# A change to a kernel

A Trainium2 kernel in raw Bass. Each change is traced through the code before it is run; then its result is given, and at the end why.

## The inputs

The reference program's inputs, by name, type and shape:

~~~text
dense_ctx: float32 [2048, 16]
ids: int32 [2048, 39]
tbl_0: float32 [1000, 16]
tbl_1: float32 [125000, 16]
tbl_2: float32 [1250, 16]
tbl_3: float32 [12500, 16]
tbl_4: float32 [125000, 16]
tbl_5: float32 [1000, 16]
tbl_6: float32 [1000, 16]
tbl_7: float32 [125000, 16]
tbl_8: float32 [1250, 16]
tbl_9: float32 [1250, 16]
tbl_10: float32 [125000, 16]
tbl_11: float32 [125000, 16]
tbl_12: float32 [1000, 16]
tbl_13: float32 [12500, 16]
tbl_14: float32 [1250, 16]
tbl_15: float32 [12500, 16]
tbl_16: float32 [1000, 16]
tbl_17: float32 [1000, 16]
tbl_18: float32 [125000, 16]
tbl_19: float32 [1000, 16]
tbl_20: float32 [125000, 16]
tbl_21: float32 [1250, 16]
tbl_22: float32 [12500, 16]
tbl_23: float32 [1250, 16]
tbl_24: float32 [125000, 16]
tbl_25: float32 [1000, 16]
tbl_26: float32 [12500, 16]
tbl_27: float32 [12500, 16]
tbl_28: float32 [1000, 16]
tbl_29: float32 [12500, 16]
tbl_30: float32 [12500, 16]
tbl_31: float32 [1000, 16]
tbl_32: float32 [125000, 16]
tbl_33: float32 [125000, 16]
tbl_34: float32 [1000, 16]
tbl_35: float32 [12500, 16]
tbl_36: float32 [12500, 16]
tbl_37: float32 [12500, 16]
tbl_38: float32 [1000, 16]
W_top1: float32 [272, 512]
b_top1: float32 [512]
W_top2: float32 [512, 256]
b_top2: float32 [256]
W_top3: float32 [256, 1]
L0_rec_w0: float32 [39, 39, 128]
L0_rec_w1: float32 [39, 64, 128]
L0_rec_w2: float32 [39, 64, 128]
L0_rec_b0: float32 [128]
L0_rec_b1: float32 [128]
L0_rec_b2: float32 [128]
~~~

## The kernel

This version passes the check below.

~~~python
import numpy as np
import concourse.bass as bass
from concourse import mybir
from concourse.alu_op_type import AluOpType as ALU
from contextlib import ExitStack
BATCH, FIELDS, DIM = 2048, 39, 16
MAPS = 128
HALF = MAPS // 2
ROWS = 128
GROUPS = BATCH // ROWS
CHAN = DIM // 2
COLS = ROWS * CHAN
BANK = 512
CHUNKS = 2 * GROUPS
SHIFTS = FIELDS // 2 + 1
PER0 = 3
N0 = -(-SHIFTS // PER0)
N1 = -(-FIELDS // 2)
TILES = N1 + N0 + N1
SPLIT = 2 * FIELDS
TRIPLE = FIELDS * PER0
PERIODIC = N1 * MAPS
BACK = PERIODIC + TRIPLE + PER0 * (N0 - 1)
PICK_W = BACK + TRIPLE
D1, D2, D3, DENSE = 272, 512, 256, 16
PAIRED = range(0, N1)
SQUARED = range(N1, N1 + N0)
LAST = range(N1 + N0, TILES)
PLAN = "FVFVFVFFVFVFFVFVFVFVFVFFFVFVFVFVFVVFVFVVFVFVFVV"
NP, NH = 8, 3
LATE = 2
LZ = 4
LAG = 2
SUB = 3
AHEAD = 4
LOW_ROWS_AT, COPY_ROWS_AT = 42, 40
KEEP_AT = 14
TURN_AT, THRICE_AT = 3, 9
OFFSET = 12
def layer_of(j):
    return 1 if j in PAIRED else 0 if j in SQUARED else 2
def rows_of(j):
    if j in SQUARED:
        u = j - N1
        return FIELDS * min(PER0, SHIFTS - PER0 * u)
    t = j if j in PAIRED else j - N1 - N0
    return HALF * min(2, FIELDS - 2 * t)
def stacked(j):
    return PLAN[j] == "V" and rows_of(j) == HALF
def rank(j, kinds):
    return sum(PLAN[i] in kinds for i in range(j))
def slot(j, kinds, ring):
    short = -rank(TILES, kinds) % ring
    whole = rank(TILES, kinds) - short * (ring - 1)
    assert whole >= 0
    r = rank(j, kinds)
    return r % ring if r < whole else (r - whole) % (ring - 1)
def earlier(j, kinds, ring):
    for back, upto in ((0, j), (1, TILES)):
        for i in reversed(range(upto)):
            if PLAN[i] in kinds and slot(i, kinds, ring) == slot(j, kinds, ring):
                return back, i
class Turn:
    def __init__(self, loop, plus):
        self.loop, self.plus = loop, plus
        self.fixed, self.odd = loop is None, plus % 2
    def shift(self, n):
        return Turn(self.loop, self.plus + n)
    def number(self):
        return self.plus
    def real(self):
        return not self.fixed or 0 <= self.plus < CHUNKS
    def count(self, per, plus):
        return self.linear(2 * per, per * self.plus + plus)
    def group(self, per, plus):
        return self.linear(per, per * (self.plus // 2) + plus)
    def linear(self, per, plus):
        return plus if self.fixed else self.loop * per + plus
def turns(engine, emit, loops=GROUPS - 1):
    for j in range(TILES):
        emit(Turn(None, -1), j)
    for p in range(2 * TILES + OFFSET):
        emit(Turn(None, p // TILES), p % TILES)
    with engine.Fori(1, loops) as g:
        for p in range(OFFSET, OFFSET + 2 * TILES):
            emit(Turn(g, p // TILES), p % TILES)
    for p in range(2 * loops * TILES + OFFSET, CHUNKS * TILES + OFFSET):
        emit(Turn(None, p // TILES), p % TILES)
def build(nc, a, out):
    f32, f32r, i32 = mybir.dt.float32, mybir.dt.float32r, mybir.dt.int32
    ACT, AX = mybir.ActivationFunctionType, mybir.AxisListType
    ALL = "FV"
    plan_f, plan_r = PLAN.count("F"), PLAN.count("V")
    kept = nc.dram_tensor("features", (GROUPS, 128, 2 * ROWS), f32, kind="Internal").ap()
    ctx = ExitStack()
    with ctx:
        def sb(name, shape, dt=f32):
            return ctx.enter_context(nc.sbuf_tensor(name, shape, dt))
        def ps(name, banks):
            return ctx.enter_context(nc.psum_tensor(name, [128, banks * BANK], f32))
        def sem(name):
            return ctx.enter_context(nc.semaphore(name))
        spread = sb("spread", [128, N1, COLS])
        w_plain = sb("w_plain", [128, plan_f, MAPS])
        w_high = sb("w_high", [128, plan_r, MAPS], f32r)
        w_low = sb("w_low", [128, plan_r, MAPS], f32r)
        pick = sb("pick", [SPLIT, PICK_W], f32r)
        ident_r = sb("ident_r", [128, 128], f32r)
        bias = sb("bias", [128, 3])
        mark = sb("mark", [128, 2])
        rows_id = sb("rows_id", [ROWS, FIELDS], i32)
        landed = sb("landed", [ROWS, FIELDS, DIM])
        rows_split = sb("rows_split", [ROWS, DIM, SPLIT], f32r)
        x_split = sb("x_split", [SPLIT, COLS], f32r)
        x_thrice = sb("x_thrice", [TRIPLE, COLS])
        maps1 = sb("maps1", [128, COLS])
        maps2 = sb("maps2", [128, COLS])
        direct01 = sb("direct01", [128, COLS])
        direct2 = sb("direct2", [128, COLS])
        sums = sb("sums", [128, 2, 2, ROWS])
        feat = sb("feat", [128, 2, ROWS])
        with nc.sbuf_tensor("low", [128, NP, COLS], f32r) as low:
            pass
        prod = sb("prod", [128, NP, COLS])
        high = sb("high", [128, NH, COLS], f32r)
        zacc = [ps("zacc_a", 2), ps("zacc_b", 2)]
        sides = [ps("side_a", 2), ps("side_b", 2)]
        s_const = sem("s_const")
        s_wload12 = sem("s_wload12")
        s_wload = sem("s_wload")
        s_zero = sem("s_zero")
        s_pick = sem("s_pick")
        s_prep = sem("s_prep")
        s_fold = sem("s_fold")
        s_ids = sem("s_ids")
        s_mark = sem("s_mark")
        s_gather = sem("s_gather")
        s_rowh = sem("s_rowh")
        s_rows = sem("s_rows")
        s_side = sem("s_side")
        s_x = sem("s_x")
        s_thrice = sem("s_thrice")
        s_spread = sem("s_spread")
        s_prod = sem("s_prod")
        s_square = sem("s_square")
        s_round = sem("s_round")
        s_lowv = sem("s_lowv")
        s_mm = sem("s_mm")
        s_z0 = sem("s_z0")
        s_z1 = sem("s_z1")
        s_z2 = sem("s_z2")
        s_sum01 = sem("s_sum01")
        s_sum2 = sem("s_sum2")
        s_feat = sem("s_feat")
        s_kept = sem("s_kept")
        s_feats = [sem(f"s_feats{n}") for n in range(4)]
        s_mlp = sem("s_mlp")
        s_dense = sem("s_dense")
        s_dense_c = sem("s_dense_c")
        s_h = sem("s_h")
        s_hc = sem("s_hc")
        s_out = sem("s_out")
        def n_kind(turn, j, kinds):
            at_start = sum(PLAN[i] in kinds for i in SQUARED)
            if turn.fixed and turn.number() < 0:
                return rank(j, kinds) - rank(N1, kinds)
            if turn.fixed and turn.number() == CHUNKS - 1 and j in LAST:
                return turn.count(rank(TILES, kinds), rank(j, kinds))
            return turn.count(rank(TILES, kinds), at_start + rank(j, kinds))
        def n_tile(turn, j, plus=0):
            if turn.fixed and turn.number() < 0:
                return j - N1 + plus
            missing = N0 - LATE if turn.fixed and turn.number() == CHUNKS - 1 and j in LAST else 0
            return turn.count(TILES, N0 + LATE + j - missing + plus)
        def n_late(turn, j):
            return n_tile(turn, j, LATE)
        def tail(of):
            split = [j for j in of if PLAN[j] == "V"]
            return split[-1] if split and split[-1] + LATE >= of[-1] else None
        def n_whole(turn, of):
            end = tail(of)
            extra = 1 + (0 if end is None else end + LATE - of[-1])
            return n_tile(turn, of[-1], extra)
        def step_back(turn, j, n):
            for _ in range(n):
                j -= 1
                if j < 0:
                    turn, j = turn.shift(-1), TILES - 1
                    if turn.fixed and turn.number() < 0:
                        return None
                if not has(turn, j):
                    return None
            return turn, j
        def n_prod(turn, j):
            return turn.count(2 * N1, j if j in PAIRED else j - N0)
        def n_square(turn, j):
            return turn.shift(1).count(N0, j - N1)
        def n_side(turn, use):
            return turn.count(SIDES, use)
        TURN_X, THRICE, SQUARE_X, SPREAD_X = 0, 1, 2, 2 + N0
        SIDES = SPREAD_X + N1
        def side(turn, use):
            return sides[(turn.plus * SIDES + use) % 2]
        def has(turn, j):
            if j in SQUARED:
                return turn.shift(1).real()
            return turn.real()
        def before(turn, j, kinds, ring):
            back, i = earlier(j, kinds, ring)
            then = turn.shift(-back) if back else turn
            if then.fixed and not has(then, i):
                return before(then, i, kinds, ring) if then.number() >= 0 or i in LAST else None
            return then, i
        staged = spread[:, :, :].rearrange("p t c -> p (t c)")
        st0a = staged[:, 0:N0 * MAPS].rearrange("p (t s) -> p t s", s=MAPS)
        st0b = staged[:, N0 * MAPS:2 * N0 * MAPS].rearrange("p (t s) -> p t s", s=MAPS)
        st1 = staged[:, 2 * N0 * MAPS:(2 * N0 + N1) * MAPS].rearrange("p (t s) -> p t s", s=MAPS)
        st2 = staged[:, (2 * N0 + N1) * MAPS:(2 * N0 + 2 * N1) * MAPS].rearrange("p (t s) -> p t s", s=MAPS)
        st_pick = staged[0:SPLIT, 8192:8192 + PICK_W]
        st_ident = staged[:, 8192 + PICK_W:8192 + PICK_W + 128]
        at = [0]
        def mlp(parts, n):
            at[0] += n
            return staged[0:parts, at[0] - n:at[0]]
        m_w1 = mlp(128, 2 * D2).rearrange("p (t n) -> p t n", t=2)
        m_w1d = mlp(DENSE, D2)
        m_w2 = mlp(128, 4 * D3).rearrange("p (t n) -> p t n", t=4)
        m_w3 = mlp(128, 2)
        m_b1 = mlp(128, 4)
        m_b2 = mlp(128, 2)
        m_dense = mlp(128, GROUPS * DENSE).rearrange("p (g e) -> p g e", e=DENSE)
        m_ctx = mlp(DENSE, BATCH)
        m_h1 = mlp(128, 2 * 4 * BANK).rearrange("p (b t n) -> p b t n", b=2, t=4)
        m_h2 = mlp(128, 2 * 2 * BANK).rearrange("p (b t n) -> p b t n", b=2, t=2)
        m_y = mlp(1, BATCH)
        m_ident = mlp(128, 128)
        m_feats = mlp(128, GROUPS * 2 * ROWS).rearrange("p (g w b) -> p g w b", g=GROUPS, w=2)
        def mlp_bank(n, m):
            k = 7 * n + m
            return zacc[k % 4 // 2][:, k % 2 * BANK:(k % 2 + 1) * BANK]
        w0, w1, w2 = a["L0_rec_w0"], a["L0_rec_w1"], a["L0_rec_w2"]
        FULL = N1 - 1
        block = ctx.enter_context(nc.Block())
        def w0_run(start, n):
            return w0.rearrange("h k s -> (h k) s")[start:start + (n - 1) * (FIELDS + 1) + 1:FIELDS + 1, :]
        @block.sync
        def _(sp):
            ids = a["ids"]
            sp.dma_start(rows_id[:, :], ids[0:ROWS, :]).then_inc(s_ids, 16)
            sp.dma_start(st_pick, a["pick"]).then_inc(s_const, 16)
            sp.dma_start(st_ident, a["ident"]).then_inc(s_const, 16)
            for n, b in enumerate(("L0_rec_b0", "L0_rec_b1", "L0_rec_b2")):
                sp.dma_start(bias[:, n:n + 1], a[b].rearrange("(p o) -> p o", o=1)).then_inc(s_const, 16)
            for w, st in ((w1, st1), (w2, st2)):
                flat = w.rearrange("h k s -> (h k) s")
                sp.dma_start(st[:, 0:FULL, :], flat[0:FULL * 128, :].rearrange("(t p) s -> p t s", p=128)
                             ).then_inc(s_wload12, 16)
                sp.dma_start(st[0:HALF, FULL, :], flat[FULL * 128:, :]).then_inc(s_wload12, 16)
            for u, s, lo, hi in W0_RUNS:
                f, g = (lo - s) % FIELDS, (lo + PER0 * u) % FIELDS
                sp.dma_start(st0a[s * FIELDS + lo:s * FIELDS + hi, u, :], w0_run(f * FIELDS + g, hi - lo)
                             ).then_inc(s_wload, 16)
            with sp.Fori(1, GROUPS) as g:
                sp.wait_ge(s_gather, g * (16 * FIELDS))
                sp.dma_start(rows_id[:, :], ids[bass.ds(g * ROWS, ROWS), :]).then_inc(s_ids, 16)
            sp.wait_ge(s_prod, 2 * N1 * CHUNKS)
            wt1, wt2 = a["W_top1"], a["W_top2"]
            loads = [
                (m_w1[0:HALF, 0, :], wt1[HALF:2 * HALF, :]), (m_w1[HALF:128, 0, :], wt1[0:HALF, :]),
                (m_w1[:, 1, :], wt1[MAPS:2 * MAPS, :]), (m_w1d, wt1[2 * MAPS:D1, :]),
                (m_w2, wt2.rearrange("(t p) n -> p t n", p=128)),
                (m_w3, a["W_top3"].rearrange("(t p) o -> p (t o)", p=128)),
                (m_b1, a["b_top1"].rearrange("(t p) -> p t", p=128)),
                (m_b2, a["b_top2"].rearrange("(t p) -> p t", p=128)),
                (m_ident, a["ident"]),
                (m_dense, a["dense_ctx"].rearrange("(g p) e -> p g e", p=128)),
            ]
            assert len(loads) == MLP_LOADS
            PER = BANK // ROWS
            for dst, src in loads:
                sp.dma_start(dst, src, allow_slow_non_contiguous=True).then_inc(s_mlp, 16)
            for n in range(4):
                sp.wait_ge(s_kept, 16 * PER * (n + 1))
                sp.dma_start(m_feats[:, PER * n:PER * (n + 1), :, :].rearrange("p g w b -> p g (w b)"),
                             kept[PER * n:PER * (n + 1), :, :].rearrange("g p c -> p g c")).then_inc(s_feats[n], 16)
            sp.wait_ge(s_hc, 28)
            sp.dma_start(out.rearrange("b o -> o b"), m_y[0:1, :]).then_inc(s_out, 16)
            sp.wait_ge(s_out, 16)
        @block.gpsimd
        def _(pool):
            tables = [a[f"tbl_{f}"] for f in range(FIELDS)]
            nc.gpsimd.memset(mark[:, :], 0.0).then_inc(s_mark, 1)
            def gather(f):
                nc.gpsimd.indirect_dma_start(
                    out=landed[:, f, :], out_offset=None, in_=tables[f],
                    in_offset=bass.IndirectOffsetOnAxis(ap=rows_id[:, f:f + 1], axis=0),
                ).then_inc(s_gather, 16)
            def emit(turn, j):
                if turn.fixed and turn.number() == -1 and j == 0:
                    pool.wait_ge(s_ids, 16)
                    for f in range(FIELDS):
                        gather(f)
                nxt = turn.shift(3 if turn.odd else 2)
                half = FIELDS // 2 + 1
                f = j if turn.odd else half + j
                if nxt.real() and f < (half if turn.odd else FIELDS):
                    if turn.odd and j == 0:
                        pool.wait_ge(s_ids, nxt.group(16, 16))
                        pool.wait_ge(s_rows, nxt.group(1, 0))
                        pool.wait_ge(s_mark, nxt.group(1, 0))
                        nc.gpsimd.tensor_tensor(mark[:, 0:1], mark[:, 0:1], mark[:, 1:2], ALU.add
                                                ).then_inc(s_mark, 1)
                    gather(f)
            turns(pool, emit, GROUPS - 2)
        @block.scalar
        def _(act):
            act.wait_ge(s_zero, 1)
            for u, s, lo, hi in W0_RUNS:
                if (u, s) != (0, 0):
                    f, g = (lo - s) % FIELDS, (lo + PER0 * u) % FIELDS
                    act.dma_start(st0b[s * FIELDS + lo:s * FIELDS + hi, u, :], w0_run(g * FIELDS + f, hi - lo)
                                  ).then_inc(s_wload, 16)
            def take(turn, layer):
                z = zacc[(turn.odd + {1: 0, 0: 1, 2: 0}[layer]) % 2]
                b = bias[:, layer:layer + 1]
                if layer == 2:
                    act.wait_ge(s_mm, n_whole(turn, LAST))
                    if not turn.fixed or turn.number() > 0:
                        act.wait_ge(s_sum2, turn.count(1, 0))
                    nc.scalar.activation(direct2[:, :], z[:, :], ACT.Relu, bias=b).then_inc(s_z2, 1)
                    return
                if layer == 0:
                    act.wait_ge(s_mm, n_whole(turn, SQUARED))
                    if turn.real():
                        act.wait_ge(s_prod, turn.count(2 * N1, N1))
                        act.wait_ge(s_sum01, turn.count(1, 1))
                    to, keep, s = maps1, HALF, s_z0
                else:
                    act.wait_ge(s_mm, n_whole(turn, PAIRED))
                    if not turn.fixed or turn.number() > 0:
                        act.wait_ge(s_prod, turn.count(2 * N1, 0))
                        act.wait_ge(s_sum01, turn.count(1, 0))
                    to, keep, s = maps2, 0, s_z1
                nc.scalar.activation(to[0:HALF, :], z[0:HALF, :], ACT.Relu, bias=b[0:HALF, :])
                nc.scalar.activation(to[HALF:128, :], z[0:HALF, :], ACT.Relu, bias=b[0:HALF, :])
                nc.scalar.activation(direct01[keep:keep + HALF, :], z[HALF:128, :], ACT.Relu,
                                     bias=b[HALF:128, :]).then_inc(s, 1)
            def high_rows():
                nc.scalar.activation(rows_split[:, :, 0:FIELDS].rearrange("p d f -> p f d"), landed[:, :, :], ACT.Copy
                                     ).then_inc(s_rowh, 1)
            def spread_tile(turn, t):
                nxt = turn.shift(1)
                rows = rows_of(t)
                if turn.fixed and turn.number() == -1 and t == 0:
                    act.wait_ge(s_prep, 1)
                act.wait_ge(s_side, n_side(nxt, SPREAD_X + t) + 1)
                if turn.real():
                    act.wait_ge(s_prod, n_prod(turn, N1 + N0 + t) + 1)
                nc.scalar.activation(spread[0:rows, t, :], side(nxt, SPREAD_X + t)[0:rows, :], ACT.Copy
                                     ).then_inc(s_spread, 1)
            def emit(turn, j):
                nxt, last = turn.shift(1), turn.shift(-1)
                if turn.fixed and turn.number() == -1 and j == 0:
                    act.wait_ge(s_gather, 16 * FIELDS)
                    high_rows()
                    act.wait_ge(s_const, 16 * 5)
                if PLAN[j] == "V" and has(turn, j):
                    h, p, rows = slot(j, "V", NH), slot(j, ALL, NP), rows_of(j)
                    if j in SQUARED:
                        act.wait_ge(s_square, n_square(turn, j) + 1)
                    else:
                        act.wait_ge(s_prod, n_prod(turn, j) + 1)
                    was = before(turn, j, "V", NH)
                    if was:
                        act.wait_ge(s_lowv, n_kind(*was, "V") + 1)
                        act.wait_ge(s_mm, (n_late if stacked(was[1]) else n_tile)(*was) + 1)
                    nc.scalar.activation(high[0:rows, h, :], prod[0:rows, p, :], ACT.Copy
                                         ).then_inc(s_round, 1)
                if nxt.real():
                    if j == TURN_AT + LAG:
                        act.wait_ge(s_side, n_side(nxt, TURN_X) + 1)
                        nc.scalar.activation(x_split[:, :], side(nxt, TURN_X)[0:SPLIT, :], ACT.Copy
                                             ).then_inc(s_x, 1)
                    if j == THRICE_AT + LAG:
                        act.wait_ge(s_side, n_side(nxt, THRICE) + 1)
                        if turn.real():
                            act.wait_ge(s_square, turn.count(N0, N0))
                        nc.scalar.activation(x_thrice[:, :], side(nxt, THRICE)[0:TRIPLE, :], ACT.Copy
                                             ).then_inc(s_thrice, 1)
                    if j == N1 + N0 - 1 + LZ:
                        take(turn, 0)
                    t = j - N1 - N0 - LAG
                    if 0 <= t:
                        spread_tile(turn, t)
                if j < LAG and turn.real():
                    spread_tile(last, N1 - LAG + j)
                if j == N1 - 1 + LZ and turn.real():
                    take(turn, 1)
                if j == LZ - 1 and last.real():
                    take(last, 2)
                if j == KEEP_AT and not turn.odd and turn.shift(-2).real():
                    done = turn.shift(-2)
                    act.wait_ge(s_feat, done.group(2, 2))
                    act.dma_start(kept[bass.ds(done.group(1, 0), 1), :, :].rearrange("g p c -> p (g c)"),
                                  feat[:, :, :].rearrange("p w b -> p (w b)")).then_inc(s_kept, 16)
                if j == COPY_ROWS_AT and not turn.odd and turn.shift(2).real():
                    act.wait_ge(s_gather, turn.group(16 * FIELDS, 2 * 16 * FIELDS))
                    act.wait_ge(s_side, n_side(nxt, TURN_X) + 1)
                    high_rows()
            turns(act, emit)
            act.wait_ge(s_feat, 2 * GROUPS)
            act.dma_start(kept[GROUPS - 1, :, :], feat[:, :, :].rearrange("p w b -> p (w b)")).then_inc(s_kept, 16)
            act.wait_ge(s_mlp, 16 * MLP_LOADS)
            for n in range(4):
                act.wait_ge(s_dense, n + 1)
                nc.scalar.activation(m_ctx[:, n * BANK:(n + 1) * BANK], sides[n % 2][0:DENSE, 0:BANK], ACT.Copy
                                     ).then_inc(s_dense_c, 1)
            for n in range(4):
                for m in range(7):
                    act.wait_ge(s_h, 7 * n + m + 1)
                    bank = mlp_bank(n, m)
                    if m < 4:
                        nc.scalar.activation(m_h1[:, n % 2, m, :], bank, ACT.Relu, bias=m_b1[:, m:m + 1]
                                             ).then_inc(s_hc, 1)
                    elif m < 6:
                        nc.scalar.activation(m_h2[:, n % 2, m - 4, :], bank, ACT.Relu, bias=m_b2[:, m - 4:m - 3]
                                             ).then_inc(s_hc, 1)
                    else:
                        nc.scalar.activation(m_y[0:1, n * BANK:(n + 1) * BANK], bank[0:1, :], ACT.Copy
                                             ).then_inc(s_hc, 1)
        @block.vector
        def _(dve):
            nc.vector.memset(st0b[:, 0, :], 0.0).then_inc(s_zero, 1)
            dve.wait_ge(s_const, 16 * 5)
            nc.vector.tensor_copy(ident_r[:, :], st_ident)
            nc.vector.tensor_copy(pick[:, :], st_pick).then_inc(s_pick, 1)
            def low_rows(n):
                dve.wait_ge(s_rowh, n)
                nc.vector.tensor_tensor(rows_split[:, :, FIELDS:SPLIT].rearrange("p d f -> p f d"), landed[:, :, :],
                                        rows_split[:, :, 0:FIELDS].rearrange("p d f -> p f d").bitcast(f32),
                                        ALU.subtract).then_inc(s_rows, 1)
            def staged_tile(j):
                rows = rows_of(j)
                return (st1[0:rows, j, :] if j in PAIRED else st0a[0:rows, j - N1, :] if j in SQUARED
                        else st2[0:rows, j - N1 - N0, :])
            def prepare(tiles, step):
                split = [j for j in tiles if PLAN[j] != "F"]
                for j in tiles:
                    if PLAN[j] == "F":
                        nc.vector.tensor_copy(w_plain[0:rows_of(j), rank(j, "F"), :], staged_tile(j))
                for j in split:
                    if stacked(j):
                        nc.vector.tensor_copy(w_high[HALF:128, rank(j, "V"), :], staged_tile(j))
                    last = nc.vector.tensor_copy(w_high[0:rows_of(j), rank(j, "V"), :], staged_tile(j))
                if split:
                    last.then_inc(s_fold, 1)
                    dve.wait_ge(s_fold, step)
                for j in split:
                    nc.vector.tensor_tensor(w_low[0:rows_of(j), rank(j, "V"), :], staged_tile(j),
                                            w_high[0:rows_of(j), rank(j, "V"), :], ALU.subtract)
            dve.wait_ge(s_wload12, 16 * 4)
            prepare([*PAIRED, *LAST], 1)
            low_rows(1)
            dve.wait_ge(s_wload, 16 * N_WLOADS)
            nc.vector.tensor_tensor(st0a[0:TRIPLE, 0:N0 - 1, :], st0a[0:TRIPLE, 0:N0 - 1, :], st0b[0:TRIPLE, 0:N0 - 1, :],
                                    ALU.add)
            fewer = rows_of(N1 + N0 - 1)
            nc.vector.tensor_tensor(st0a[0:fewer, N0 - 1, :], st0a[0:fewer, N0 - 1, :], st0b[0:fewer, N0 - 1, :],
                                    ALU.add).then_inc(s_fold, 1)
            dve.wait_ge(s_fold, 2)
            prepare(SQUARED, 3)
            nc.vector.memset(sums[:, :, :, :], 0.0).then_inc(s_prep, 1)
            def low_part(turn, j):
                rows = rows_of(j)
                whole, top = prod[0:rows, slot(j, ALL, NP), :], high[0:rows, slot(j, "V", NH), :]
                dve.wait_ge(s_round, n_kind(turn, j, "V") + 1)
                to = high[HALF:128, slot(j, "V", NH), :] if stacked(j) else low[0:rows, slot(j, ALL, NP), :]
                nc.vector.tensor_tensor(to, whole, top, ALU.subtract).then_inc(s_lowv, 1)
            def product(turn, j):
                rows = rows_of(j)
                to = prod[0:rows, slot(j, ALL, NP), :]
                was = before(turn, j, ALL, NP)
                if was:
                    if stacked(was[1]):
                        dve.wait_ge(s_lowv, n_kind(*was, "V") + 1)
                    else:
                        dve.wait_ge(s_mm, (n_tile if PLAN[was[1]] == "F" else n_late)(*was) + 1)
                if j in SQUARED:
                    u, nxt = j - N1, turn.shift(1)
                    if u == 0:
                        dve.wait_ge(s_thrice, nxt.count(1, 1))
                    dve.wait_ge(s_side, n_side(nxt, SQUARE_X + u) + 1)
                    nc.vector.tensor_tensor(to, side(nxt, SQUARE_X + u)[0:rows, :], x_thrice[0:rows, :],
                                            ALU.mult).then_inc(s_square, 1)
                    return
                t = j if j in PAIRED else j - N1 - N0
                if j in PAIRED:
                    if t == 0:
                        dve.wait_ge(s_z0, turn.count(1, 1))
                    dve.wait_ge(s_spread, turn.count(N1, t + 1))
                elif t == 0:
                    dve.wait_ge(s_z1, turn.count(1, 1))
                maps = maps1 if j in PAIRED else maps2
                nc.vector.tensor_tensor(to, spread[0:rows, t, :], maps[0:rows, :], ALU.mult).then_inc(s_prod, 1)
            def channel_sum(turn, which):
                src, ready, done = ((direct01, s_z1, s_sum01), (direct2, s_z2, s_sum2))[which]
                dve.wait_ge(ready, turn.count(1, 1))
                if not turn.odd and (not turn.fixed or turn.number() > 0):
                    dve.wait_ge(s_feat, turn.count(1, 0))
                nc.vector.tensor_reduce(sums[:, which, turn.odd, :],
                                        src[:, :].rearrange("p (d b) -> p b d", b=ROWS), AX.X, ALU.add
                                        ).then_inc(done, 1)
            def feature(turn, which):
                dve.wait_ge((s_sum01, s_sum2)[which], turn.count(1, 1))
                if which == 0 and (not turn.fixed or turn.number() > 1):
                    dve.wait_ge(s_kept, turn.group(16, 0))
                nc.vector.tensor_tensor(feat[:, which, :],
                                        sums[:, which, 0, :], sums[:, which, 1, :], ALU.add).then_inc(s_feat, 1)
            def emit(turn, j):
                nxt, last = turn.shift(1), turn.shift(-1)
                if has(turn, j):
                    product(turn, j)
                then, i = (turn, j - SUB) if j >= SUB else (last, j - SUB + TILES)
                if PLAN[i] == "V" and has(then, i):
                    low_part(then, i)
                if j == LOW_ROWS_AT and not turn.odd and turn.shift(2).real():
                    low_rows(turn.group(1, 2))
                if turn.real() and j == N1 + LZ + 2:
                    channel_sum(turn, 0)
                if turn.real() and turn.odd and j == N1 + LZ + 4:
                    feature(turn, 0)
                if last.real() and j == LZ + 2:
                    channel_sum(last, 1)
                if last.real() and last.odd and j == LZ + 4:
                    feature(last, 1)
            turns(dve, emit)
        @block.tensor
        def _(pe):
            def contract(turn, j):
                layer = layer_of(j)
                z = zacc[(turn.odd + {1: 0, 0: 1, 2: 0}[layer]) % 2]
                rows = rows_of(j)
                of = {1: PAIRED, 0: SQUARED, 2: LAST}[layer]
                first, last = j == of[0], j == of[-1] and tail(of) is None
                if first and layer == 1:
                    pe.wait_ge(s_z0, turn.count(1, 1))
                    if not turn.fixed or turn.number() > 0:
                        pe.wait_ge(s_z1, turn.count(1, 0))
                if first and layer == 0 and turn.real():
                    if not turn.fixed or turn.number() > 0:
                        pe.wait_ge(s_z2, turn.count(1, 0))
                if first and layer == 2:
                    pe.wait_ge(s_z1, turn.count(1, 1))
                def mm(hf, w, x, start, stop):
                    return nc.tensor.matmul(z[:, hf * BANK:(hf + 1) * BANK], w, x[:, hf * BANK:(hf + 1) * BANK],
                                            start=start, stop=stop)
                if PLAN[j] == "F":
                    if j in SQUARED:
                        pe.wait_ge(s_square, n_square(turn, j) + 1)
                    else:
                        pe.wait_ge(s_prod, n_prod(turn, j) + 1)
                    x = prod[0:rows, slot(j, ALL, NP), :]
                    for hf in range(2):
                        done = mm(hf, w_plain[0:rows, rank(j, "F"), :], x, first, last)
                else:
                    h, r = slot(j, "V", NH), rank(j, "V")
                    pe.wait_ge(s_round, n_kind(turn, j, "V") + 1)
                    for hf in range(2):
                        low_weights = mm(hf, w_low[0:rows, r, :], high[0:rows, h, :], first, False)
                    if stacked(j):
                        done = low_weights
                    else:
                        for hf in range(2):
                            done = mm(hf, w_high[0:rows, r, :], high[0:rows, h, :], False, False)
                return done
            def contract_low(turn, j):
                layer, rows = layer_of(j), rows_of(j)
                z = zacc[(turn.odd + {1: 0, 0: 1, 2: 0}[layer]) % 2]
                r = rank(j, "V")
                last = j == tail({1: PAIRED, 0: SQUARED, 2: LAST}[layer])
                pe.wait_ge(s_lowv, n_kind(turn, j, "V") + 1)
                x = low[0:rows, slot(j, ALL, NP), :]
                if stacked(j):
                    rows, x = 2 * HALF, high[:, slot(j, "V", NH), :]
                for hf in range(2):
                    cols = slice(hf * BANK, (hf + 1) * BANK)
                    done = nc.tensor.matmul(z[:, cols], w_high[0:rows, r, :], x[:, cols], start=False, stop=last)
                return done
            def side_work(turn, j):
                nxt = turn.shift(1)
                if not nxt.real():
                    return
                def pick_fields(use, first, n):
                    for hf in range(2):
                        cols = slice(hf * BANK, (hf + 1) * BANK)
                        done = nc.tensor.matmul(side(nxt, use)[0:n, cols], pick[:, first:first + n],
                                                x_split[:, cols], start=True, stop=True)
                    done.then_inc(s_side, 1)
                if j == TURN_AT:
                    pe.wait_ge(s_rows, nxt.group(1, 1))
                    if turn.real():
                        pe.wait_ge(s_spread, turn.count(N1, N1 - 1))
                    for d in range(CHAN):
                        done = nc.tensor.matmul(side(nxt, TURN_X)[0:SPLIT, d * ROWS:(d + 1) * ROWS],
                                                rows_split[:, nxt.odd * CHAN + d, :], ident_r[:, :],
                                                start=d * ROWS % BANK == 0, stop=(d + 1) * ROWS % BANK == 0,
                                                skip_group_check=True)
                    done.then_inc(s_side, 1)
                if j == THRICE_AT:
                    pe.wait_ge(s_x, nxt.count(1, 1))
                    if turn.real():
                        pe.wait_ge(s_spread, turn.count(N1, N1))
                    pick_fields(THRICE, BACK, TRIPLE)
                u = j - N1 + AHEAD
                if 0 <= u < N0:
                    if u == 1:
                        pe.wait_ge(s_thrice, nxt.count(1, 1))
                    elif u > 1:
                        pe.wait_ge(s_square, nxt.count(N0, u - 1))
                    pick_fields(SQUARE_X + u, PERIODIC + PER0 * u, TRIPLE)
                t = j - N1 - N0
                if 0 <= t:
                    if t < 2:
                        pe.wait_ge(s_square, nxt.count(N0, N0 - 1 + t))
                    else:
                        pe.wait_ge(s_spread, nxt.count(N1, t - 1))
                    pick_fields(SPREAD_X + t, t * MAPS, MAPS)
            def emit(turn, j):
                if turn.fixed and turn.number() == -1 and j == 0:
                    pe.wait_ge(s_pick, 1)
                if turn.fixed and turn.number() == -1 and j == N1:
                    pe.wait_ge(s_prep, 1)
                if has(turn, j):
                    done = contract(turn, j)
                    then = step_back(turn, j, LATE)
                    if then and PLAN[then[1]] == "V":
                        done = contract_low(*then)
                    done.then_inc(s_mm, 1)
                if turn.fixed and (turn.number(), j) in (
                        (-1, SQUARED[-1]), (CHUNKS - 1, PAIRED[-1]), (CHUNKS - 1, TILES - 1)):
                    for i in range(j - LATE + 1, j + 1):
                        if PLAN[i] == "V":
                            done = contract_low(turn, i)
                        else:
                            done = nc.tensor.matmul(zacc[1 if j in SQUARED else 0][0:2, 0:2], ident_r[0:2, 0:2], ident_r[0:2, 0:2],
                                                    start=True, stop=True)
                        done.then_inc(s_mm, 1)
                side_work(turn, j)
            turns(pe, emit)
            pe.wait_ge(s_mlp, 16 * MLP_LOADS)
            for n in range(4):
                if n >= 2:
                    pe.wait_ge(s_dense_c, n - 1)
                for g in range(4):
                    done = nc.tensor.matmul(sides[n % 2][0:DENSE, g * ROWS:(g + 1) * ROWS], m_dense[:, 4 * n + g, :],
                                            m_ident, start=g == 0, stop=g == 3, skip_group_check=True)
                done.then_inc(s_dense, 1)
            pe.wait_ge(s_z2, CHUNKS)
            for n in range(4):
                cols = slice(n * BANK, (n + 1) * BANK)
                x = m_feats[:, n * BANK // ROWS:(n + 1) * BANK // ROWS, :, :]
                for m in range(7):
                    k = 7 * n + m
                    if m == 0:
                        pe.wait_ge(s_dense_c, n + 1)
                        pe.wait_ge(s_feats[n], 16)
                    if m in (4, 6):
                        pe.wait_ge(s_hc, k)
                    elif k >= 4:
                        pe.wait_ge(s_hc, k - 3)
                    bank = mlp_bank(n, m)
                    if m < 4:
                        ms = slice(m * 128, (m + 1) * 128)
                        nc.tensor.matmul(bank, m_w1[:, 0, ms], x[:, :, 0, :], start=True, stop=False)
                        nc.tensor.matmul(bank, m_w1[:, 1, ms], x[:, :, 1, :], start=False, stop=False)
                        done = nc.tensor.matmul(bank, m_w1d[:, ms], m_ctx[:, cols], start=False, stop=True)
                    elif m < 6:
                        ms = slice((m - 4) * 128, (m - 3) * 128)
                        for q in range(4):
                            done = nc.tensor.matmul(bank, m_w2[:, q, ms], m_h1[:, n % 2, q, :],
                                                    start=q == 0, stop=q == 3)
                    else:
                        for q in range(2):
                            done = nc.tensor.matmul(bank[0:1, :], m_w3[:, q:q + 1], m_h2[:, n % 2, q, :],
                                                    start=q == 0, stop=q == 1)
                    done.then_inc(s_h, 1)
MLP_LOADS = 10
def w0_runs():
    runs = []
    for j in range(SHIFTS):
        u, s = divmod(j, PER0)
        cuts = sorted({0, s, FIELDS - PER0 * u, FIELDS})
        runs += [(u, s, lo, hi) for lo, hi in zip(cuts, cuts[1:])]
    return runs
W0_RUNS = w0_runs()
N_WLOADS = 2 * len(W0_RUNS) - sum(u == s == 0 for u, s, _, _ in W0_RUNS)
def selections():
    pick = np.zeros((SPLIT, PICK_W), np.float32)
    for at in (0, FIELDS):
        for f in range(FIELDS):
            pick[at + f, f * HALF:(f + 1) * HALF] = 1.0
            pick[at + f, PERIODIC + f:BACK:FIELDS] = 1.0
            for s in range(PER0):
                pick[at + f, BACK + s * FIELDS + (f + s) % FIELDS] = 1.0
    return pick
def kernel(**inputs):
    import concourse.bacc as _bacc
    from concourse.bass_utils import run_bass_kernel_spmd as _run
    nc = _bacc.Bacc("TRN2", target_bir_lowering=False, num_devices=1)
    arrays, args = {}, {}
    given = {name: np.ascontiguousarray(x) for name, x in inputs.items()}
    given["pick"] = selections()
    given["ident"] = np.eye(128, dtype=np.float32)
    for name, x in given.items():
        arrays[f"in_{name}"] = x
        args[name] = nc.dram_tensor(f"in_{name}", x.shape, mybir.dt.from_np(x.dtype), kind="ExternalInput").ap()
    out = nc.dram_tensor("out", (BATCH, 1), mybir.dt.float32, kind="ExternalOutput").ap()
    build(nc, args, out)
    return _run(nc, [arrays], core_ids=[0]).results[0]["out"]
~~~

## The check

Each version is built for the chip and then run in the instruction-level simulator with its race detector on. The run must end, and the outputs must be finite and agree with the reference within bounds. A version can fail by a data race, a semaphore race, a deadlock, NaN or inf, wrong values, a read of memory that it has not written, or a refusal by the build. The simulator fills memory that was never written with NaN and refuses most reads of bytes that still belong to an earlier tile.

## Change 1, to the kernel above

~~~diff
--- before.py
+++ after.py
@@ -23,6 +23,7 @@
 BACK = PERIODIC + TRIPLE + PER0 * (N0 - 1)
 PICK_W = BACK + TRIPLE
 D1, D2, D3, DENSE = 272, 512, 256, 16
+CTX = 64 + DENSE
 PAIRED = range(0, N1)
 SQUARED = range(N1, N1 + N0)
 LAST = range(N1 + N0, TILES)
@@ -100,6 +101,8 @@
             return ctx.enter_context(nc.psum_tensor(name, [128, banks * BANK], f32))
         def sem(name):
             return ctx.enter_context(nc.semaphore(name))
+        with nc.sbuf_tensor("spread_r", [128, N1, COLS], f32r) as spread_r:
+            pass
         spread = sb("spread", [128, N1, COLS])
         w_plain = sb("w_plain", [128, plan_f, MAPS])
         w_high = sb("w_high", [128, plan_r, MAPS], f32r)
@@ -157,6 +160,13 @@
         s_mlp = sem("s_mlp")
         s_dense = sem("s_dense")
         s_dense_c = sem("s_dense_c")
+        s_ctx = sem("s_ctx")
+        s_gaps = sem("s_gaps")
+        s_top = sem("s_top")
+        s_fh = sem("s_fh")
+        s_fl = sem("s_fl")
+        s_h1h = sem("s_h1h")
+        s_h1l = sem("s_h1l")
         s_h = sem("s_h")
         s_hc = sem("s_hc")
         s_out = sem("s_out")
@@ -219,26 +229,32 @@
         st_pick = staged[0:SPLIT, 8192:8192 + PICK_W]
         st_ident = staged[:, 8192 + PICK_W:8192 + PICK_W + 128]
         at = [0]
+        staged_r = spread_r[:, :, :].rearrange("p t c -> p (t c)")
         def mlp(parts, n):
             at[0] += n
-            return staged[0:parts, at[0] - n:at[0]]
-        m_w1 = mlp(128, 2 * D2).rearrange("p (t n) -> p t n", t=2)
-        m_w1d = mlp(DENSE, D2)
-        m_w2 = mlp(128, 4 * D3).rearrange("p (t n) -> p t n", t=4)
-        m_w3 = mlp(128, 2)
-        m_b1 = mlp(128, 4)
-        m_b2 = mlp(128, 2)
-        m_dense = mlp(128, GROUPS * DENSE).rearrange("p (g e) -> p g e", e=DENSE)
-        m_ctx = mlp(DENSE, BATCH)
-        m_h1 = mlp(128, 2 * 4 * BANK).rearrange("p (b t n) -> p b t n", b=2, t=4)
-        m_h2 = mlp(128, 2 * 2 * BANK).rearrange("p (b t n) -> p b t n", b=2, t=2)
-        m_y = mlp(1, BATCH)
-        m_ident = mlp(128, 128)
-        m_feats = mlp(128, GROUPS * 2 * ROWS).rearrange("p (g w b) -> p g w b", g=GROUPS, w=2)
-        def mlp_bank(n, m):
-            k = 7 * n + m
+            assert at[0] <= N1 * COLS
+            return staged[0:parts, at[0] - n:at[0]], staged_r[0:parts, at[0] - n:at[0]]
+        def cut(views, shape):
+            return [v.rearrange("p (t n) -> p t n", t=shape) for v in views]
+        m_w1, m_w1l = cut(mlp(128, 2 * D2), 2)
+        m_w1h = cut(mlp(128, 2 * D2), 2)[1]
+        m_w2, m_w2l = cut(mlp(128, 4 * D3), 4)
+        m_w2h = cut(mlp(128, 4 * D3), 4)[1]
+        m_w1d = mlp(DENSE, D2)[0]
+        m_wc0, m_wc = mlp(CTX, D2)
+        m_ctx0, m_ctx = mlp(CTX, BATCH)
+        m_w3, m_b1, m_b2, m_ident = mlp(128, 2)[0], mlp(128, 4)[0], mlp(128, 2)[0], mlp(128, 128)[0]
+        m_dense = mlp(128, GROUPS * DENSE)[0].rearrange("p (g e) -> p g e", e=DENSE)
+        m_feats, m_fl = [v.rearrange("p (g w b) -> p g w b", g=GROUPS, w=2) for v in mlp(128, GROUPS * 2 * ROWS)]
+        m_fh = mlp(128, GROUPS * 2 * ROWS)[1].rearrange("p (g w b) -> p g w b", g=GROUPS, w=2)
+        m_h1h = cut(mlp(128, 2 * 4 * BANK), 8)[1]
+        m_h1, m_h1l = [v[:, 0:4, :].rearrange("p s (h c) -> p (s h) c", c=BANK) for v in (prod, low)]
+        m_h2 = prod[:, 4:6, :].rearrange("p s (h c) -> p (s h) c", c=BANK)
+        m_y = prod[0:1, 6:8, :].rearrange("p s c -> p (s c)")
+        def mlp_bank(k):
             return zacc[k % 4 // 2][:, k % 2 * BANK:(k % 2 + 1) * BANK]
         w0, w1, w2 = a["L0_rec_w0"], a["L0_rec_w1"], a["L0_rec_w2"]
+        PER = BANK // ROWS
         FULL = N1 - 1
         block = ctx.enter_context(nc.Block())
         def w0_run(start, n):
@@ -276,7 +292,6 @@
                 (m_dense, a["dense_ctx"].rearrange("(g p) e -> p g e", p=128)),
             ]
             assert len(loads) == MLP_LOADS
-            PER = BANK // ROWS
             for dst, src in loads:
                 sp.dma_start(dst, src, allow_slow_non_contiguous=True).then_inc(s_mlp, 16)
             for n in range(4):
@@ -411,23 +426,34 @@
             act.wait_ge(s_feat, 2 * GROUPS)
             act.dma_start(kept[GROUPS - 1, :, :], feat[:, :, :].rearrange("p w b -> p (w b)")).then_inc(s_kept, 16)
             act.wait_ge(s_mlp, 16 * MLP_LOADS)
-            for n in range(4):
-                act.wait_ge(s_dense, n + 1)
-                nc.scalar.activation(m_ctx[:, n * BANK:(n + 1) * BANK], sides[n % 2][0:DENSE, 0:BANK], ACT.Copy
-                                     ).then_inc(s_dense_c, 1)
-            for n in range(4):
-                for m in range(7):
-                    act.wait_ge(s_h, 7 * n + m + 1)
-                    bank = mlp_bank(n, m)
-                    if m < 4:
-                        nc.scalar.activation(m_h1[:, n % 2, m, :], bank, ACT.Relu, bias=m_b1[:, m:m + 1]
-                                             ).then_inc(s_hc, 1)
-                    elif m < 6:
-                        nc.scalar.activation(m_h2[:, n % 2, m - 4, :], bank, ACT.Relu, bias=m_b2[:, m - 4:m - 3]
-                                             ).then_inc(s_hc, 1)
-                    else:
-                        nc.scalar.activation(m_y[0:1, n * BANK:(n + 1) * BANK], bank[0:1, :], ACT.Copy
-                                             ).then_inc(s_hc, 1)
+            act.wait_ge(s_gaps, 1)
+            for i in range(2):
+                act.wait_ge(s_dense, i + 1)
+                for at_ in (0, 32):
+                    last = nc.scalar.activation(m_ctx[at_:at_ + DENSE, i * COLS:(i + 1) * COLS],
+                                                sides[i][0:DENSE, :], ACT.Copy)
+                last.then_inc(s_dense_c, 1)
+            def high_features(n):
+                act.wait_ge(s_feats[n], 16)
+                nc.scalar.activation(m_fh[:, PER * n:PER * (n + 1), :, :], m_feats[:, PER * n:PER * (n + 1), :, :],
+                                     ACT.Copy).then_inc(s_fh, 1)
+            high_features(0)
+            for k, (layer, n, m) in enumerate(MLP_STEPS):
+                act.wait_ge(s_h, k + 1)
+                bank = mlp_bank(k)
+                if layer == 1:
+                    i = n % 2 * 4 + m
+                    nc.scalar.activation(m_h1[:, i, :], bank, ACT.Relu, bias=m_b1[:, m:m + 1]).then_inc(s_hc, 1)
+                    act.wait_ge(s_hc, k + 1)
+                    nc.scalar.activation(m_h1h[:, i, :], m_h1[:, i, :], ACT.Copy).then_inc(s_h1h, 1)
+                    if m == 0 and n < 3:
+                        high_features(n + 1)
+                elif layer == 2:
+                    nc.scalar.activation(m_h2[:, n % 2 * 2 + m, :], bank, ACT.Relu, bias=m_b2[:, m:m + 1]
+                                         ).then_inc(s_hc, 1)
+                else:
+                    nc.scalar.activation(m_y[0:1, n * BANK:(n + 1) * BANK], bank[0:1, :], ACT.Copy
+                                         ).then_inc(s_hc, 1)
         @block.vector
         def _(dve):
             nc.vector.memset(st0b[:, 0, :], 0.0).then_inc(s_zero, 1)
@@ -529,11 +555,45 @@
                     channel_sum(turn, 0)
                 if turn.real() and turn.odd and j == N1 + LZ + 4:
                     feature(turn, 0)
+                if turn.fixed and turn.number() == CHUNKS and j == SUB:
+                    split_top()
                 if last.real() and j == LZ + 2:
                     channel_sum(last, 1)
                 if last.real() and last.odd and j == LZ + 4:
                     feature(last, 1)
+            def split_top():
+                nc.vector.memset(m_wc0, 0.0)
+                nc.vector.memset(m_ctx0, 0.0).then_inc(s_gaps, 1)
+                dve.wait_ge(s_gaps, 1)
+                dve.wait_ge(s_mlp, 16 * MLP_LOADS)
+                nc.vector.tensor_copy(m_w1h, m_w1)
+                for at_ in (0, 64):
+                    nc.vector.tensor_copy(m_wc[at_:at_ + DENSE, :], m_w1d)
+                nc.vector.tensor_copy(m_w2h, m_w2).then_inc(s_fold, 1)
+                dve.wait_ge(s_fold, 4)
+                nc.vector.tensor_tensor(m_wc[32:32 + DENSE, :], m_w1d, m_wc[0:DENSE, :], ALU.subtract)
+                nc.vector.tensor_tensor(m_w1l, m_w1, m_w1h, ALU.subtract).then_inc(s_top, 1)
+                nc.vector.tensor_tensor(m_w2l, m_w2, m_w2h, ALU.subtract).then_inc(s_top, 1)
             turns(dve, emit)
+            def low_features(n):
+                dve.wait_ge(s_fh, n + 1)
+                part = slice(PER * n, PER * (n + 1))
+                nc.vector.tensor_tensor(m_fl[:, part, :, :], m_feats[:, part, :, :], m_fh[:, part, :, :],
+                                        ALU.subtract).then_inc(s_fl, 1)
+            for i in range(2):
+                dve.wait_ge(s_dense_c, i + 1)
+                cols = slice(i * COLS, (i + 1) * COLS)
+                nc.vector.tensor_tensor(m_ctx[64:CTX, cols], sides[i][0:DENSE, :], m_ctx[0:DENSE, cols],
+                                        ALU.subtract).then_inc(s_ctx, 1)
+            low_features(0)
+            for n in range(4):
+                for m in range(4):
+                    dve.wait_ge(s_h1h, 4 * n + m + 1)
+                    i = n % 2 * 4 + m
+                    nc.vector.tensor_tensor(m_h1l[:, i, :], m_h1[:, i, :], m_h1h[:, i, :], ALU.subtract
+                                            ).then_inc(s_h1l, 1)
+                    if m == 0 and n < 3:
+                        low_features(n + 1)
         @block.tensor
         def _(pe):
             def contract(turn, j):
@@ -649,42 +709,49 @@
             turns(pe, emit)
             pe.wait_ge(s_mlp, 16 * MLP_LOADS)
             for n in range(4):
-                if n >= 2:
-                    pe.wait_ge(s_dense_c, n - 1)
-                for g in range(4):
-                    done = nc.tensor.matmul(sides[n % 2][0:DENSE, g * ROWS:(g + 1) * ROWS], m_dense[:, 4 * n + g, :],
-                                            m_ident, start=g == 0, stop=g == 3, skip_group_check=True)
-                done.then_inc(s_dense, 1)
+                for g in range(PER):
+                    done = nc.tensor.matmul(sides[n // 2][0:DENSE, n % 2 * BANK + g * ROWS:n % 2 * BANK + (g + 1) * ROWS],
+                                            m_dense[:, PER * n + g, :], m_ident, start=g == 0, stop=g == PER - 1,
+                                            skip_group_check=True)
+                if n % 2:
+                    done.then_inc(s_dense, 1)
             pe.wait_ge(s_z2, CHUNKS)
-            for n in range(4):
-                cols = slice(n * BANK, (n + 1) * BANK)
-                x = m_feats[:, n * BANK // ROWS:(n + 1) * BANK // ROWS, :, :]
-                for m in range(7):
-                    k = 7 * n + m
+            pe.wait_ge(s_ctx, 2)
+            for k, (layer, n, m) in enumerate(MLP_STEPS):
+                if k >= 4:
+                    pe.wait_ge(s_hc, k - 3)
+                bank = mlp_bank(k)
+                ms = slice(m * 128, (m + 1) * 128)
+                if layer == 1:
                     if m == 0:
-                        pe.wait_ge(s_dense_c, n + 1)
-                        pe.wait_ge(s_feats[n], 16)
-                    if m in (4, 6):
-                        pe.wait_ge(s_hc, k)
-                    elif k >= 4:
-                        pe.wait_ge(s_hc, k - 3)
-                    bank = mlp_bank(n, m)
-                    if m < 4:
-                        ms = slice(m * 128, (m + 1) * 128)
-                        nc.tensor.matmul(bank, m_w1[:, 0, ms], x[:, :, 0, :], start=True, stop=False)
-                        nc.tensor.matmul(bank, m_w1[:, 1, ms], x[:, :, 1, :], start=False, stop=False)
-                        done = nc.tensor.matmul(bank, m_w1d[:, ms], m_ctx[:, cols], start=False, stop=True)
-                    elif m < 6:
-                        ms = slice((m - 4) * 128, (m - 3) * 128)
-                        for q in range(4):
-                            done = nc.tensor.matmul(bank, m_w2[:, q, ms], m_h1[:, n % 2, q, :],
-                                                    start=q == 0, stop=q == 3)
-                    else:
-                        for q in range(2):
-                            done = nc.tensor.matmul(bank[0:1, :], m_w3[:, q:q + 1], m_h2[:, n % 2, q, :],
-                                                    start=q == 0, stop=q == 1)
-                    done.then_inc(s_h, 1)
+                        pe.wait_ge(s_fl, n + 1)
+                    if k == 0:
+                        pe.wait_ge(s_top, 1)
+                    groups = slice(PER * n, PER * (n + 1))
+                    nc.tensor.matmul(bank, m_wc[:, ms], m_ctx[:, n * BANK:(n + 1) * BANK], start=True, stop=False)
+                    for w in range(2):
+                        nc.tensor.matmul(bank, m_w1l[:, w, ms], m_fh[:, groups, w, :], start=False, stop=False)
+                        nc.tensor.matmul(bank, m_w1h[:, w, ms], m_fh[:, groups, w, :], start=False, stop=False)
+                        done = nc.tensor.matmul(bank, m_w1h[:, w, ms], m_fl[:, groups, w, :], start=False, stop=w == 1)
+                elif layer == 2:
+                    if n == m == 0:
+                        pe.wait_ge(s_top, 2)
+                    for q in range(4):
+                        i = n % 2 * 4 + q
+                        if m == 0:
+                            pe.wait_ge(s_h1l, 4 * n + q + 1)
+                        nc.tensor.matmul(bank, m_w2l[:, q, ms], m_h1h[:, i, :], start=q == 0, stop=False)
+                        nc.tensor.matmul(bank, m_w2h[:, q, ms], m_h1h[:, i, :], start=False, stop=False)
+                        done = nc.tensor.matmul(bank, m_w2h[:, q, ms], m_h1l[:, i, :], start=False, stop=q == 3)
+                else:
+                    pe.wait_ge(s_hc, MLP_STEPS.index((2, n, 1)) + 1)
+                    for q in range(2):
+                        done = nc.tensor.matmul(bank[0:1, :], m_w3[:, q:q + 1], m_h2[:, n % 2 * 2 + q, :],
+                                                start=q == 0, stop=q == 1)
+                done.then_inc(s_h, 1)
 MLP_LOADS = 10
+MLP_STEPS = [(layer, n, m) for layer, n in ((1, 0), (1, 1), (2, 0), (1, 2), (3, 0), (2, 1), (1, 3), (3, 1), (2, 2),
+                                            (2, 3), (3, 2), (3, 3)) for m in range({1: 4, 2: 2, 3: 1}[layer])]
 def w0_runs():
     runs = []
     for j in range(SHIFTS):
~~~

### Trace

1. The diff in order.
 - `CTX = 80`.
 - `spread_r` is opened and closed just before `spread`: f32r, same shape.
 - Seven semaphores are added.
 - The `mlp` views are rewritten. `m_h1`, `m_h1l`, `m_h2` and `m_y` move onto `prod`/`low`. `mlp_bank(k)` changes. `PER` is hoisted.
 - The ACT tail gets two dense copies, `high_features`, and the `MLP_STEPS` loop.
 - DVE gets `split_top` at turn CHUNKS, j 3, plus low parts after `turns`.
 - The PE tail has dense in `sides[n // 2]`, then split matmuls in `MLP_STEPS` order.
 - `MLP_STEPS` is added.

2. Alias. `spread_r` is freed before `spread` is allocated with the same byte size, exactly as `low` and `prod` are arranged. Both therefore start at the same address, and SBUF does not grow.

3. Column total in `staged`, limit 20*1024 = 20480.
 - w1 and w1h bring it to 2048, w2 and w2h to 4096.
 - w1d reaches 4608, wc 5120, ctx 7168.
 - w3, b1, b2 and ident reach 7304, dense 7560.
 - feats reaches 11656, fh 15752, h1h 19848.
 The assert holds. In `prod`, slots 0:4 give eight 512-column pieces, 4:6 give four, and 6:8 on partition 0 give 2048 columns for `m_y`. None overlap except the intended pair `m_h1`/`m_h1l`.

4. Is `split_top` emitted, and once only? The last `turns` range ends at CHUNKS*47+12, so turn 32 has j 0..11 and j 3 occurs once, fixed. At j 0, 1, 2 DVE emits `low_part` for tiles 44, 45 and 46. All products precede it.

5. Does it deadlock? It waits for `s_mlp` at 160. SP sends those ten loads after `s_prod` reaches 2*20*32, all of which DVE has already issued. The `s_kept` waits come only after the loads on SP. `channel_sum(last, 1)` at j 6 and `feature` at j 8 are delayed, but nothing in the ten loads needs them. ACT's `take(last, 2)` at j 3 needs only PE and an earlier `s_sum2`. The chain is acyclic.

6. The memsets of `m_wc0` (columns 4608..5119) and `m_ctx0` (5120..7167) start before `s_mlp`. Who else touches those bytes? The earlier readers are DVE products, and DVE's `s_round` waits in `low_part` cover them, since ACT waits for `s_prod` before it raises `s_round`. ACT's last spread writes were awaited through `s_spread` by PAIRED products of turn 31, and no later spread is issued since turn 32 is not real. SP's loads use disjoint columns. DVE waits for `s_gaps` before its copies, and ACT waits for `s_gaps` before writing `m_ctx`. This closes.

7. `s_fold`: the old increments are 1 in the first `prepare`, 2 after the addition, and 3 in `prepare(SQUARED, 3)`, since tiles 21 and 25 are V. The copy to `m_w2h` makes 4, and `wait_ge(s_fold, 4)` is met only by it. The w1h and wc copies sit before it on the strict FIFO. The subtractions read `m_wc[0:16]`, `m_w1h` and `m_w2h` after that wait. The in-place outputs `m_w1l` and `m_w2l` have the same element addresses as their first input, so each element is read before it is replaced.

8. Dense part. PE's `s_mlp` wait implies all products, so `sides` has no live readers. For n 0 and 1 it fills the banks of `sides[0]` with increment 1; for n 2 and 3 it fills `sides[1]` with increment 2. ACT copies `sides[i][0:16]` to partitions 0 and 32, and `s_dense_c` follows the second copy. DVE then reads `sides[i]` and `m_ctx[0:16]` and writes 64..79. While DVE reads `sides[0]`, ACT may read `sides[1]`: the banks differ, so the collision rule in the Trainium skill's PSUM page is kept. The removed `s_dense_c` wait guarded reuse of a side, and neither side is reused now.

9. Values. `m_wc` is high, low, high in rows 0, 32, 64; `m_ctx` is high, high, low. The products are hh, lh, hl. Gap rows are zero on both sides, so unwritten NaN cannot enter with K=80. The operands start at partitions 0, 32 or 64. DVE pairs both start in quadrant 0, so the VectorE hang condition for different quadrants does not arise.

10. Features. `high_features(n)` waits for `s_feats[n]`, reads `m_feats` and writes `m_fh`. `low_features(n)` waits for `s_fh` n+1 before overwriting the same bytes as `m_fl`. PE waits for `s_fl` n+1. First trip: ACT emits `high_features(0)` before step 0, and PE needs `s_ctx` 2, `s_fl` 1, `s_top` 1, all issued by DVE without needing `s_h`. Next trip: `high_features(1)` follows step 0, `low_features(1)` follows h1l(0,0), and PE asks for `s_fl` 2 at k 4. No cycle.

11. Steps by k: (1,0) 0..3, (1,1) 4..7, (2,0) 8..9, (1,2) 10..13, (3,0) 14, (2,1) 15..16, (1,3) 17..20, (3,1) 21, (2,2) 22..23, (2,3) 24..25, (3,2) 26, (3,3) 27. The total is 28, matching SP's `wait_ge(s_hc, 28)`. Bank reuse at k waits for `s_hc` k-3, meaning step k-4 is evacuated.

12. Is h1 overwritten too early? ACT writes `m_h1` piece 0 for n=2 after `s_h` 11, so PE steps 8 and 9, the readers of n=0, are done. They had waited for `s_h1l` 4, so the DVE writes are done too. For n=3, `s_h` 18 covers readers 15 and 16. `m_h1h` has the same cover. `m_h1` is read after ACT's own `s_hc` k+1 wait. DVE overwrites only after `s_h1h` 4n+m+1.

13. h2: (2,2) rewrites after k 22, past reader 14; (2,3) after k 24, past reader 21. PE's layer-3 waits are 10, 17, 24 and 26, each the right completion. The first write of `prod` comes after `s_h` 1, behind every PE read of `prod`/`low`. DVE's `low_part` reads precede `s_ctx`.

14. PSUM groups: layer 1 has `start=True` on the wc matmul and stop at w 1; layer 2 starts at q 0 and stops at q 3; each has its own bank. `zacc` is free by `s_z2` = 32, after ACT's in-order takes.

15. Dtypes: every split matmul has both operands f32r, written through f32r views. The exception is the zero gaps, which are written as f32, where rounding changes nothing. The Trainium skill does not say that this is refused.

16. Weighing: the riskiest new accesses are the in-place `m_h1l` and its rewrite two batches later, closed by `s_h1h` and by `act.wait_ge(s_h, k + 1)`, and the early memset, closed by DVE's `s_round` waits and `s_gaps`. No fault was found; a small risk remains in the zeroed gaps read as f32r. The forecast is a pass.

Verdict before the run: it passes the check (chance of passing: 87 in 100).

### Result

The version read memory that it had not written, or went out of bounds.

~~~text
RuntimeError: Attempt to read data for sbuf tensor spread_r (id: 6) accessed memory that's potentially conflicting with
  - spread (line 99, 
~~~

## Why change 1 failed

Another version passed the same check. Against the failing version:

~~~diff
--- before.py
+++ after.py
@@ -241,8 +241,8 @@
         m_w2, m_w2l = cut(mlp(128, 4 * D3), 4)
         m_w2h = cut(mlp(128, 4 * D3), 4)[1]
         m_w1d = mlp(DENSE, D2)[0]
-        m_wc0, m_wc = mlp(CTX, D2)
-        m_ctx0, m_ctx = mlp(CTX, BATCH)
+        m_wc = mlp(CTX, D2)[1]
+        m_ctx = mlp(CTX, BATCH)[1]
         m_w3, m_b1, m_b2, m_ident = mlp(128, 2)[0], mlp(128, 4)[0], mlp(128, 2)[0], mlp(128, 128)[0]
         m_dense = mlp(128, GROUPS * DENSE)[0].rearrange("p (g e) -> p g e", e=DENSE)
         m_feats, m_fl = [v.rearrange("p (g w b) -> p g w b", g=GROUPS, w=2) for v in mlp(128, GROUPS * 2 * ROWS)]
@@ -562,8 +562,8 @@
                 if last.real() and last.odd and j == LZ + 4:
                     feature(last, 1)
             def split_top():
-                nc.vector.memset(m_wc0, 0.0)
-                nc.vector.memset(m_ctx0, 0.0).then_inc(s_gaps, 1)
+                nc.vector.memset(m_wc.bitcast(f32), 0.0)
+                nc.vector.memset(m_ctx.bitcast(f32), 0.0).then_inc(s_gaps, 1)
                 dve.wait_ge(s_gaps, 1)
                 dve.wait_ge(s_mlp, 16 * MLP_LOADS)
                 nc.vector.tensor_copy(m_w1h, m_w1)
~~~

`spread_r` and `spread` are two tensors over the same bytes: `with nc.sbuf_tensor("spread_r", ...)` closes with `pass`, then `spread = sb("spread", ...)` takes the space. The message shows the rule: a read through `spread_r` is refused where the bytes belong to `spread`.

`mlp` returns both views. `m_wc0, m_wc = mlp(CTX, D2)` and `m_ctx0, m_ctx = mlp(CTX, BATCH)` let the memsets write zeros through `spread`. The copies and subtractions then write only rows 0..15, 32..47 and 64..79 through `spread_r`. Rows 16..31 and 48..63, 32 of the 80, remain written under `spread`. The layer-1 matmul `nc.tensor.matmul(bank, m_wc[:, ms], m_ctx[:, n * BANK:(n + 1) * BANK], ...)` reads all 80 rows through `spread_r`. The message names the tensors, not the instruction, but this matmul is the only reader of those gap rows, and the repair changes only the name under which they are zeroed.

Both hunks of the repair go together: the first keeps only view `[1]`, the second zeroes `m_wc.bitcast(f32)` and `m_ctx.bitcast(f32)`, so the gap rows are written under the name that is read. The bytes and zeros are identical. The repair therefore satisfies the check's ownership rule and changes no data. By the code a chip would find zeros at those addresses, ordered by `s_gaps`, so only the checker objects; the chip was not run.

The trace in hindsight. Step 9 went wrong. It said "Gap rows are zero on both sides, so unwritten NaN cannot enter with K=80", which establishes the value at the address but not the tensor name it was written under. Step 6 followed the `m_wc0` and `m_ctx0` memsets only for ordering, and step 2 treated the alias as a matter of space. Step 15 came nearest, naming gaps "written as f32", but asked only about rounding and dtype.

The printed code showed the difference: `return staged[...], staged_r[...]` puts `m_wc0` in `spread` and `m_wc` in `spread_r`, and the check states that most reads of bytes still belonging to an earlier tile are refused. Counting writers of rows 16..31 under `spread_r` gives none. The other `spread_r` reads, such as `m_w1h` and `m_fh`, are fully written under that name first.

Step 4 has a smaller slip that does not bear on the failure: `PLAN[44]` is "F", so DVE emits `low_part` only for tiles 45 and 46, not for tile 44.

To carry over. When a change lays a second SBUF tensor name over live bytes, check for each operand that every row it reads, gap rows included, was last written through that same name, because most reads of zeros written through the other name are refused by this simulator.
